# A change to a kernel

A Trainium2 kernel in raw Bass. Each change is traced through the code before it is run; then its result is given, and at the end why.

## The inputs

From the reference program:

~~~python
kernel_name = 'mk_decoder_preln_d2_seqx_r4_bdb4b0'
~~~

The reference program's inputs, by name, type and shape:

~~~text
x: float32 [32, 128, 256]
ctx_1024: float32 [32, 128, 256]
L0_attn_Wq: float32 [256, 256]
L0_attn_bq: float32 [256]
L0_attn_Wk: float32 [256, 256]
L0_attn_bk: float32 [256]
L0_attn_Wv: float32 [256, 256]
L0_attn_bv: float32 [256]
L0_xattn_W_Q: float32 [16, 256, 16]
L0_xattn_W_K: float32 [16, 256, 16]
L0_xattn_W_V: float32 [16, 256, 16]
L0_xattn_g_w: float32 [256, 256]
L0_xattn_g_b: float32 [256]
L0_xattn_out_w: float32 [256, 256]
L0_xattn_out_b: float32 [256]
L0_ffn_Wg: float32 [256, 8]
L0_ffn_W1: float32 [8, 256, 512]
L0_ffn_W2: float32 [8, 256, 512]
L0_ffn_W3: float32 [8, 512, 256]
L1_attn_omega_proj_w: float32 [2016, 256]
L1_attn_omega_proj_b: float32 [2016]
L1_attn_omega_out_w: float32 [256, 64]
L1_attn_omega_out_b: float32 [256]
L1_attn_vq_proj_in_w: float32 [64, 256]
L1_attn_vq_proj_in_b: float32 [64]
L1_attn_vq_proj_out_w: float32 [256, 64]
L1_attn_vq_proj_out_b: float32 [256]
L1_attn_codebook: float32 [64, 64]
L1_attn_omega_mix: float32 []
L1_attn_vq_mix: float32 []
L1_attn_norm_w: float32 [256]
L1_xattn_Wq: float32 [256, 256]
L1_xattn_bq: float32 [256]
L1_xattn_Wk: float32 [256, 16]
L1_xattn_bk: float32 [16]
L1_xattn_Wv: float32 [256, 16]
L1_xattn_bv: float32 [16]
L1_ffn_routing_W: float32 [8, 256]
L1_ffn_expert_bias: float32 [8]
L1_ffn_sW1: float32 [256, 128]
L1_ffn_sb1: float32 [128]
L1_ffn_sW2: float32 [128, 256]
L1_ffn_sb2: float32 [256]
L1_ffn_rW1: float32 [8, 256, 128]
L1_ffn_rb1: float32 [8, 128]
L1_ffn_rW2: float32 [8, 128, 256]
L1_ffn_rb2: float32 [8, 256]
~~~

## The kernel

This version passes the check below. Parts that the changes do not touch are left out, as marked.

~~~python
import concourse.bass as bass
from concourse import mybir
from contextlib import ExitStack
f32 = mybir.dt.float32
f16 = mybir.dt.float16
bf16 = mybir.dt.bfloat16
i32 = mybir.dt.int32
u32 = mybir.dt.uint32
ALU = mybir.AluOpType
ACT = mybir.ActivationFunctionType
AX = mybir.AxisListType.X
B, S, D = 32, 128, 256
P = 128
DC = D // P
GB = 4
GT = GB * S
NG = B // GB
LN_EPS = 1e-5
E = 8
ONES = 32
TERMS = ((0, 0), (0, 1), (1, 0))
NH, HD = 16, 16
# ... lines 23 to 26 left out
    def sb(self, name, shape, dt=f32):
        return self.scope.enter_context(self.nc.sbuf_tensor(self.prefix + name, shape, dt))
    def ps(self, name, shape, dt=f32):
        return self.scope.enter_context(self.nc.psum_tensor(self.prefix + name, shape, dt))
# ... lines 31 to 38 left out
def spread(ap, n):
    return ap.unsqueeze(2).broadcast_to((ap.shape[0], ap.shape[1], n))
def repeat(ap, n):
    return ap.unsqueeze(1).broadcast_to((ap.shape[0], n, ap.shape[1]))
# ... lines 43 to 45 left out
        self.apart, self.apart2, self.both, self.dev, self.devs, self.mean, self.ve = (
            c.sb("rs_" + n, [P, GB]) for n in "apart apart2 both dev devs mean ve".split())
# ... lines 48 to 69 left out
    def __init__(self, c, X, ident, power, turn, used, kept=None):
        self.X, self.ident, self.power, self.turn, self.used = X, ident, power, turn, used
# ... lines 72 to 76 left out
        self.xh = c.sb("xh", [P, DC, GT], f16)
        self.xl = c.sb("xl", [P, DC, GT], f16)
        self.rstd_done = c.sem("ln_rstd_done")
        self.xn_done = c.sem("ln_xn_done")
        self.turned = c.sem("ln_turned")
        self.xh_done = c.sem("xh_done")
        self.xl_done = c.sem("xl_done")
# ... lines 84 to 97 left out
    def transpose(self, pe, g):
        pe.wait_ge(self.xn_done, g * GB + GB)
        for dc in range(DC):
            for b in range(GB):
                last = pe.transpose(self.turn[:, dc, b * S:(b + 1) * S], self.row(g, b)[:, dc * P:(dc + 1) * P],
                                    self.ident[:, :])
        last.then_inc(self.turned, 1)
    def high(self, act, g, first=False):
        act.wait_ge(self.turned, g + 1)
        if not first:
            sem, per = self.used
            act.wait_ge(sem, g * per)
        act.activation(self.xh[:, :, :], self.turn[:, :, :], ACT.Copy).then_inc(self.xh_done, 1)
    def low(self, dve, g):
        dve.wait_ge(self.xh_done, g + 1)
        dve.tensor_tensor(self.xl[:, :, :], self.turn[:, :, :], self.xh[:, :, :], ALU.subtract)\
           .then_inc(self.xl_done, 1)
# ... lines 115 to 129 left out
        self.loaded = {n: c.sem("ahead_" + n) for n in self.sources}
    def held(self, name):
        at, views = 0, []
# ... lines 133 to 142 left out
        self.loaded, self.views, self.factor = ahead.loaded[name], ahead.held(name), factor
        self.parts = [(flat(hi[:]), flat(lo[:])) for hi, lo in parts]
        self.count = len(parts)
        self.high_done, self.low_done = c.sem("weights_high_done"), c.sem("weights_low_done")
    def high(self, act, which=None):
        act.wait_ge(self.loaded, 16 * self.count)
        for n in which or range(self.count):
            act.activation(self.parts[n][0], self.views[n], ACT.Copy, scale=self.factor).then_inc(self.high_done, 1)
    def low(self, dve, which=None):
        for n in which or range(self.count):
            dve.wait_ge(self.high_done, n + 1)
            dve.scalar_tensor_tensor(self.parts[n][1], self.views[n], self.factor, self.parts[n][0],
                                     ALU.mult, ALU.subtract).then_inc(self.low_done, 1)
class SplitLoaded:
    WIDE, RING = 2048, 2
# ... lines 158 to 165 left out
        self.loaded = [c.sem(f"loaded{i}") for i in range(self.RING)]
        self.high_done, self.low_done = c.sem("high_done"), c.sem("low_done")
    def stage(self, n):
        at = n % self.RING * self.WIDE
# ... lines 170 to 175 left out
    def high(self, act):
        for n, (src, hi, lo, factor) in enumerate(self.pieces):
            act.wait_ge(self.loaded[n % self.RING], 16 * (n // self.RING + 1))
            act.activation(hi, self.stage(n), ACT.Copy, scale=factor).then_inc(self.high_done, 1)
    def low(self, dve):
        for n, (src, hi, lo, factor) in enumerate(self.pieces):
            dve.wait_ge(self.high_done, n + 1)
            dve.scalar_tensor_tensor(lo, self.stage(n), factor, hi, ALU.mult, ALU.subtract).then_inc(self.low_done, 1)
def project_features(pe, out, weight, cols, moving, done=None):
    steps = [(dc, a, b) for dc in range(DC) for a, b in TERMS]
    for n, (dc, a, b) in enumerate(steps):
        last = pe.matmul(out, weight[a][:, dc, cols], moving[b][:, dc, :], start=(n == 0), stop=(n == len(steps) - 1))
    return last
def project_tokens(pe, out, weight, cols, still, tokens):
    steps = [(dc, a, b) for dc in range(DC) for a, b in TERMS]
    for n, (dc, a, b) in enumerate(steps):
        last = pe.matmul(out, still[a][:, dc, tokens], weight[b][:, dc, cols], start=(n == 0),
                         stop=(n == len(steps) - 1))
    return last
def softmax_attention(nc, sems, X, ident, power, A, ahead):
    SCALE = 16.0
    HALVES_SCALE = 256.0
    FEATURES = DC * GB
    with ExitStack() as scope:
        c = Core(nc, scope, sems, "a_")
        W = {n: [c.sb(f"w{n}{t}", [P, DC, D], f16) for t in range(2)] for n in "qkv"}
        split = SplitHeld(c, ahead, "softmax_attention", [W[n] for n in "qkv"], SCALE)
# ... lines 203 to 206 left out
        xh, xl = ([c.sb(f"{n}{i}", [P, DC, GT], f16) for i in range(2)] for n in ("xh", "xl"))
# ... lines 208 to 244 left out
        R, later, later_in = A["retention_W"], dict(zip(RETENTION, ahead.held("retention"))), ahead.loaded["retention"]
# ... lines 246 to 248 left out
        with nc.Block() as block:
# ... lines 250 to 469 left out
            def _(act):
# ... lines 471 to 482 left out
                def exp_k(g):
# ... lines 484 to 486 left out
                    for n in range(FEATURES):
                        act.activation(samples(ex["k"])[:, n, :], samples(pC)[:, n, :], ACT.Exp, bias=nb["k"][:, n:n + 1],
                                       scale=1.0 / SCALE).then_inc(s["kexp"], 1)
# ... lines 490 to 508 left out
                def piece_upper(w):
                    def work(n):
                        act.wait_ge(piece_in[w][n % 2], 16 * (n // 2 + 1))
                        if n >= 2:
                            act.wait_ge(piece_out[w][n % 2], 32 * (n // 2))
                        act.activation(ph[w][n % 2][:, :], pf[w][n % 2][:, :], ACT.Copy, scale=HALVES_SCALE)\
                           .then_inc(piece_high[w], 1)
                    return work
# ... lines 517 to 532 left out
                act.activation(bq16[ONES:ONES + 1, :], bq[ONES:ONES + 1, :], ACT.Copy, scale=SCALE).then_inc(s["bias_high"], 1)
# ... lines 534 to 560 left out
def starts(value, n):
    return isinstance(value, int) and value == n
def own_steps(dve, s):
    count = [0]
    def wait(n):
        count[0] += n
# ... lines 567 to 575 stand in the diff
    SCALE = 256.0
    HID = HIDDEN
    HC = HID // P
    with ExitStack() as scope:
        c = Core(nc, scope, sems, "m_")
        owner = c.sb("owner", [P, TILES], i32)
        fetch, deliver = c.sb("fetch", [P, BLOCKS], u32), c.sb("deliver", [P, BLOCKS], u32)
        W1, W2 = ([c.sb(f"w{n}{t}", [P, E, DC, HID], f16) for t in range(2)] for n in (1, 2))
        W3 = [c.sb(f"w3{t}", [P, E, HC, D], f16) for t in range(2)]
        weights = [(A["split_w"][i, t], flat(w[t][:])) for i, w in enumerate((W1, W2, W3)) for t in range(2)]
        with ExitStack() as routing:
            dispatch(nc, Core(nc, routing, sems, "mr_"), X, ident, power, A, ahead, SCALE, weights, owner, fetch,
                     deliver)
        with ExitStack() as tiles:
            expert_tiles(nc, Core(nc, tiles, sems, "mt_"), ahead.area, ident, W1, W2, W3, SCALE, HC, owner, fetch,
                         deliver, A["token_rows"], A["expert_results"], flat(A["L1_attn_Wp"]), A["omega_parts"])
def dispatch(nc, r, X, ident, power, A, ahead, SCALE, weights, owner, fetch, deliver):
    ROWS_RING = 3
    PAIR = 2 * GB
# ... lines 595 to 597 left out
    lower = r.sb("lower", [P, E * E])
    before, ones = r.sb("before", [P, P], f16), r.sb("ones", [P, P], f16)
    tile_start = r.sb("tile_start", [P, TILES])
# ... lines 601 to 603 left out
    apart, apart2, both, dev, devs, mean, ve, rstd, shift = (
        r.sb(n, [P, B]) for n in "apart apart2 both dev devs mean ve rstd shift".split())
    rows = [r.sb(f"rows{i}", [P, GB, D]) for i in range(ROWS_RING)]
    xh, xl = ([r.sb(f"{n}{i}", [P, DC, GT], f16) for i in range(2)] for n in ("xh", "xl"))
    low, val, first, masked, second, picked = (
        r.sb(n, [P, B, E]) for n in "low val first masked second picked".split())
    at = masked
    chosen16 = r.sb("chosen16", [P, B, E], f16)
    top, best, top2, best2, ex, tot = (r.sb(n, [P, B]) for n in "top best top2 best2 ex tot".split())
# ... lines 613 to 619 stand in the diff
    held = [r.sb(f"held{i}", [P, PER, 2, BLOCKS], f16) for i in range(2)]
    second_choice, kept, token, unused, target = (
        r.sb(n, [P, BLOCKS]) for n in "second_choice kept token unused target".split())
    turn = [r.ps(f"turn{i}", [P, DC, GT]) for i in range(2)]
    logits = r.ps("logits", [P, 512])[:, 0:B * E].rearrange("p (b e) -> p b e", e=E)
    counts = r.ps("counts", [P, 512])[:, 0:(B + 1) * E].rearrange("p (b e) -> p b e", e=E)
    inverse = r.ps("inverse", [P, 512])[:, 0:2 * BLOCKS].rearrange("p (a n) -> p a n", a=2)
# ... lines 627 to 633 left out
    with nc.Block() as block:
        @block.sync
        def _(sp):
            for t, n in ((tile_start, "tile_start"), (lanes, "lanes"), (turns, "turns"), (behind, "behind_expert")):
# ... lines 638 to 644 left out
        def _(pe):
            def transpose(g):
                pe.wait_ge(s["xn"], GB * (g + 1))
                if g >= 2:
                    pe.wait_ge(s["xl"], g - 1)
                for dc in range(DC):
                    for b in range(GB):
                        last = pe.transpose(turn[g % 2][:, dc, b * S:(b + 1) * S],
                                            rows[g % ROWS_RING][:, b, dc * P:(dc + 1) * P], ident[:, :])
                last.then_inc(s["turned"], 1)
# ... lines 655 to 668 left out
            pe.matmul(counts[:, 0:B, :], before[:, :], chosen16[:, :, :], start=True, stop=False,
                      skip_group_check=True)
# ... lines 671 to 683 left out
        def _(act):
            def norm(g):
# ... lines 686 to 689 left out
                for b in range(g * GB, g * GB + GB):
                    act.activation(rows[g % ROWS_RING][:, b % GB, :], X[:, b, :], ACT.Identity,
                                   scale=rstd[:, b:b + 1], bias=shift[:, b:b + 1]).then_inc(s["xn"], 1)
            def high(g):
                act.wait_ge(s["turned"], g + 1)
                if g >= 2:
                    act.wait_ge(s["logits_done"], g - 1)
                act.activation(xh[g % 2][:, :, :], turn[g % 2][:, :, :], ACT.Copy).then_inc(s["xh"], 1)
# ... lines 698 to 742 left out
        def _(dve):
            wait = own_steps(dve, s["step"])
            def step(instruction):
                instruction.then_inc(s["step"], 1)
                wait(1)
# ... lines 748 to 801 left out
            dve.tensor_reduce(top2[:, :], masked[:, :, :], AX, ALU.max).then_inc(s["top2_ready"], 1)
            dve.wait_ge(s["top2_ready"], 1)
            earliest(val, best2, second, masked, spread(top2[:, :], E))
            dve.tensor_tensor(chosen16[:, :, :], first[:, :, :], second[:, :, :], ALU.add).then_inc(s["chosen_ready"], 1)
            dve.wait_ge(s["exp"], 1)
            step(dve.tensor_scalar(tot[:, :], ex[:, :], 1.0, None, ALU.add))
            step(dve.reciprocal(part[:, 0, :], tot[:, :]))
            step(dve.tensor_tensor(part[:, 1, :], part[:, 0, :], ex[:, :], ALU.mult))
# ... lines 810 to 822 stand in the diff
            ROUND = 1.5 * 2.0 ** 23
            step(dve.tensor_scalar(block_f[:, :, :], slot_f[:, :, :], 1.0 / P, 0.5 / P - 0.5, ALU.mult, ALU.add))
            step(dve.tensor_scalar(block_f[:, :, :], block_f[:, :, :], ROUND, ROUND, ALU.add, ALU.subtract))
            step(dve.tensor_copy(block16[:, :], block_f[:, :, :].rearrange("p k b -> p (k b)")))
            step(dve.scalar_tensor_tensor(lane16[:, :], block_f[:, :, :].rearrange("p k b -> p (k b)"), -float(P),
                                          slot_f[:, :, :].rearrange("p k b -> p (k b)"), ALU.mult, ALU.add))
            for n in range(CHUNKS):
                mine = slice(n * PER, (n + 1) * PER)
                if n >= 2:
                    dve.wait_ge(s["inverted"], n - 1)
                dve.tensor_tensor(in_block[n % 2][:, :, :], repeat(lanes[:, 0:BLOCKS], PER),
                                  spread(block16[:, mine], BLOCKS), ALU.is_equal).then_inc(s["in_block"], 1)
                dve.tensor_tensor(in_lane[n % 2][:, :, :], repeat(lanes[:, :], PER),
                                  spread(lane16[:, mine], P), ALU.is_equal).then_inc(s["in_lane"], 1)
# ... lines 837 to 844 stand in the diff
            step(dve.tensor_scalar(second_choice[:, :], inverse[:, 1, :], 64.0, None, ALU.is_ge))
            step(dve.scalar_tensor_tensor(kept[:, :], second_choice[:, :], -64.0, inverse[:, 1, :], ALU.mult, ALU.add))
            step(dve.scalar_tensor_tensor(token[:, :], inverse[:, 0, :], float(B), kept[:, :], ALU.mult, ALU.add))
            step(dve.tensor_scalar(fetch[:, :], token[:, :], -1.0, 0.0, ALU.add, ALU.max))
            step(dve.scalar_tensor_tensor(unused[:, :], token[:, :], 0.0, spare[:, :], ALU.is_equal, ALU.mult))
            step(dve.scalar_tensor_tensor(target[:, :], second_choice[:, :], float(B * S), token[:, :], ALU.mult, ALU.add))
            step(dve.scalar_tensor_tensor(deliver[:, :], target[:, :], -1.0, unused[:, :], ALU.add, ALU.add))
def expert_tiles(nc, c, area, ident, W1, W2, W3, SCALE, HC, owner, fetch, deliver, rows,
                 results, omega, omega_parts):
    HALF = HC // 2
    BLK = TILE // P
# ... lines 856 to 862 stand in the diff
    sg, t_, h = ([area[:, (2 * n + i) * HALF * TILE:(2 * n + i + 1) * HALF * TILE].rearrange(
        "p (a t) -> p a t", a=HALF) for i in range(2)] for n in range(3))
# ... lines 865 to 879 stand in the diff
    with nc.Block() as block:
        @block.sync
        def _(sp):
            for n in range(len(pieces) + PIECES_IN_FLIGHT):
                if n >= PIECES_IN_FLIGHT:
                    m = n - PIECES_IN_FLIGHT
                    sp.wait_ge(piece_low, m + 1)
                    for t, half in enumerate((ph, pl)):
# ... lines 888 to 895 left out
        def _(pool):
# ... lines 897 to 911 stand in the diff
                gather(n)
            for n in range(TILES):
# ... lines 914 to 929 stand in the diff
            def up(n, p, half, e, first):
                pe.wait_ge(xl_done, n + 1)
                if not first:
                    pe.wait_ge(h_done, 2 * n - 1 + half)
                for ps, W, sem in ((pU, W1, u_done), (pV, W2, v_done)):
                    steps = [(dc, x, y) for dc in range(DC) for x, y in TERMS]
                    for j in range(HALF):
                        cols = slice((half * HALF + j) * P, (half * HALF + j + 1) * P)
# ... lines 938 to 941 left out
            def down(n, half, e, first):
                pe.wait_ge(hl_done, 2 * n + half + 1)
                if half == 0 and not first:
                    pe.wait_ge(y_copied, n)
                for j in range(HALF):
                    for a in range(BLK):
                        for m, (x, y) in enumerate(TERMS):
                            last = pe.matmul(pY[:, a, :], (hh, hl)[x][half][:, j, a * P:(a + 1) * P],
                                             W3[y][:, e, half * HALF + j, :],
# ... lines 951 to 976 stand in the diff
                    act.wait_ge(t_done, 2 * n - 1 + half)
                act.activation(sg[half][:, :, :], pU[half][:, :, :], ACT.Sigmoid, scale=1.0 / SCALE).then_inc(sg_done, 1)
            def hidden_high(n, half, first):
                act.wait_ge(h_done, 2 * n + half + 1)
                if not first:
                    act.wait_ge(down_done, 2 * n - 1 + half)
                act.activation(hh[half][:, :, :], h[half][:, :, :], ACT.Copy).then_inc(hh_done, 1)
            def result(n, k, p, old):
                act.wait_ge(down_done, 2 * n + 2)
# ... lines 986 to 991 stand in the diff
                if n >= PIECES_IN_FLIGHT:
                    act.wait_ge(piece_out[i], 32 * (n // PIECES_IN_FLIGHT))
                act.activation(ph[i][:, :], pf[i][:, :], ACT.Copy, scale=OMEGA_SCALE).then_inc(piece_high, 1)
            def step(n, k, p, age):
                sigmoid(n, 0, age == 0)
# ... lines 997 to 1018 stand in the diff
                    dve.wait_ge(hl_done, 2 * n - 1 + half)
                dve.tensor_tensor(t_[half][:, :, :], pU[half][:, :, :], sg[half][:, :, :], ALU.mult).then_inc(t_done, 1)
                dve.wait_ge(t_done, 2 * n + half + 1)
                dve.wait_ge(v_done, 2 * n + half + 1)
                dve.scalar_tensor_tensor(h[half][:, :, :], t_[half][:, :, :], 1.0 / SCALE / SCALE, pV[half][:, :, :],
                                         ALU.mult, ALU.mult).then_inc(h_done, 1)
            def hidden_low(n, half):
                dve.wait_ge(hh_done, 2 * n + half + 1)
                dve.tensor_tensor(hl[half][:, :, :], h[half][:, :, :], hh[half][:, :, :], ALU.subtract)\
                   .then_inc(hl_done, 1)
# ... lines 1029 to 1038 stand in the diff
                dve.scalar_tensor_tensor(pl[i][:, :], pf[i][:, :], OMEGA_SCALE, ph[i][:, :], ALU.mult, ALU.subtract)\
# ... lines 1040 to 1048 stand in the diff
    RET = QK * QK * SCALE
    UNIT = 4
    UNITS = GB * NH // UNIT
    ROWS = 3 * HD
    HALVES = 3
# ... lines 1054 to 1060 left out
    with ExitStack() as scope:
        c = Core(nc, scope, sems, "r_")
        W = A["retention_W"]
# ... lines 1064 to 1074 left out
        stored = {n: [c.sem(f"{n}_stored{i}") for i in range(2)] for n in "qk"}
        loaded = {n: [c.sem(f"{n}_loaded{i}") for i in range(HALVES)] for n in "qk"}
# ... lines 1077 to 1079 left out
        rows = c.sb("bias_rows", [P, 2 * D], f16)
# ... lines 1081 to 1084 left out
        xh, xl = (c.sb(n, [P, DC, GT], f16) for n in ("xh", "xl"))
        ch, cl = ([c.sb(f"{n}{i}", [P, DC, GT], f16) for i in range(2)] for n in ("ch", "cl"))
        turned = {n: c.sb(n + "turned", [P, DC, GT]) for n in "qk"}
# ... lines 1088 to 1090 left out
        split = {n: c.sb(n + "split", [P, 2, DC, GT], f16) for n in "qk"}
# ... lines 1092 to 1107 left out
        def whole(t):
            return t[:, :, :, :].rearrange("p h b t -> p (h b t)").bitcast(f32)
# ... lines 1110 to 1280 left out
                def step(t):
                    n = unit(t, 0)
                    if n is not None:
                        score(n)
                    m = sample(t, 2)
                    if m is not None:
                        weigh(m)
                    m = sample(t, 5)
                    if m is not None:
                        unturn(m)
                    for a in range(2):
                        for at, work in ((-42, project_k), (-38, turn_rows), (-30, project_gate), (-28, project_q),
                                         (-24, project_v), (28, turn_gated), (32, project_out)):
                            g = due(t, at + a)
                            if g is not None:
                                work(g, a)
# ... lines 1297 to 1313 left out
                    dve.tensor_tensor(xl[:, :, :], turning(g)[:, :, :], xh[:, :, :], ALU.subtract).then_inc(s["xl"], 1)
# ... lines 1315 to 1403 left out
                def high(n, g):
                    act.wait_ge(s[n + "_added"], DC * (g + 1))
                    if g > 0:
                        act.wait_ge(stored[n][(g - 1) % 2], 64 * ((g - 1) // 2 + 1))
                    act.activation(split[n][:, 0, :, :], turned[n][:, :, :], ACT.Copy).then_inc(s[n + "h"], 1)
# ... lines 1409 to 1543 left out
    base = (np.arange(0, HD, 2, dtype=f) + f(0.4 * HD)) / f(1.4 * HD)
    powers = (np.arange(-(S // 2), S - S // 2, dtype=f) / f(512.0))[:, None]
    scale = base[None, :] ** powers
# ... lines 1547 to 1560 left out
def lie_rotation(nc, sems, X, ident, power, A, ahead):
    PSCALE, HSCALE, GSCALE, WSCALE = 16.0, 64.0, 16.0, 256.0
    PAIR = 2 * GB
    HALF = B // 2
# ... lines 1565 to 1572 left out
        apart, apart2, both, dev, mean, ve, rstd, shift = (
            c.sb(n, [P, B]) for n in "apart apart2 both dev mean ve rstd shift".split())
# ... lines 1575 to 1590 left out
        at = 3 * WIDE
        for n, rows, width in (("vq", B, LD), ("vsq", B, LD), ("csq", CODES, LD), ("bo2", B, D), ("vnorm", B, LD), ("cnorm", CODES, LD), ("vT", LD, B),
                               ("cT", LD, CODES), ("sc", B, CODES), ("eq", B, CODES), ("val", B, CODES), ("hot", B, CODES),
                               ("hotT", CODES, B), ("dif", B, LD), ("vqo", B, LD), ("vqoT", LD, B), ("sh1", B, D),
                               ("shifted", B, D), ("shift16_0", B, D // 2), ("shift16_1", B, D // 2)):
# ... lines 1596 to 1618 left out
        pV = banks[3][:, 512:1024]
# ... lines 1620 to 1622 left out
        pY = [banks[n][:, :].rearrange("p (b d) -> p b d", b=GB) for n in (1, 2)]
# ... lines 1624 to 1764 left out
                def high(g):
                    act.wait_ge(s["turned"], g + 1)
                    act.activation(hT[0][:, g * GT:(g + 1) * GT], pT[:, g % 2, :], ACT.Copy).then_inc(s["high"], 1)
# ... lines 1768 to 1841 left out
                wait = own_steps(dve, s["step"])
                def step(ins):
                    ins.then_inc(s["step"], 1)
                    wait(1)
# ... lines 1846 to 1880 left out
                def low(g):
                    tokens = each(g * GT, GT)
                    dve.wait_ge(s["high"], g + 1)
                    dve.tensor_tensor(hT[1][:, tokens], pT[:, g % 2, :], hT[0][:, tokens], ALU.subtract)\
                       .then_inc(s["low"], 1)
# ... lines 1886 to 2018 left out
def one_key_attention(nc, sems, X, ident, power, A, ahead):
    SCALE = 256.0
# ... lines 2021 to 2025 left out
    RING = 8
# ... lines 2027 to 2040 left out
    with ExitStack() as scope:
# ... lines 2042 to 2045 left out
        split = SplitHeld(c, ahead, "mqa", [Wq, Wk, Wv], SCALE)
# ... lines 2047 to 2063 left out
        xh, xl = (c.sb(n, [P, DC, GT], f16) for n in ("xh", "xl"))
# ... lines 2065 to 2068 left out
        rows = c.sb("bias_rows", [P, width], f16)
# ... lines 2070 to 2084 left out
        PAIR = 2 * GB
# ... lines 2086 to 2104 left out
        def whole(t):
            return t[:, :, :, :].rearrange("p c b t -> p (c b t)").bitcast(f32)
# ... lines 2107 to 2385 left out
                def low(g, dc):
                    dve.wait_ge(s["xh"], DC * g + dc + 1)
                    dve.tensor_tensor(xl[:, dc, :], pP[:, dc, :], xh[:, dc, :], ALU.subtract).then_inc(s["xl"], 1)
# ... lines 2389 to 2431 left out
                wait = own_steps(dve, e["step"])
# ... lines 2433 to 2666 left out
                def step(i, u):
                    g = due(i, u, -48)
                    if g is not None:
                        power_of_var(g)
                    if (i, u) == (NG - 2, 5):
                        pool.wait_ge(e["ve"], 1)
                        pool.tensor_tensor(e_rstd[:, :], e_ve[:, :], power[:, 0:PAIR], ALU.pow).then_inc(e["rstd"], 1)
                    m = sample(i, u, ADD_AT)
                    if m is not None:
                        add(m)
# ... lines 2677 to 2679 left out
def moe_silu(nc, sems, X, ident, power, A, ahead):
    SCALE = 256.0
    TINY = 1e-30
    N = E + 1
    RING = 3
    PAIR = 2 * GB
# ... lines 2686 to 2689 left out
    CF = 64
# ... lines 2691 to 2696 left out
    with ExitStack() as scope:
        c = Core(nc, scope, sems, "s_")
        r = Core(nc, scope, sems, "sr_")
        pU = [c.ps(f"pU{i}", [P, GT]) for i in range(RING)]
        pY = c.ps("pY", [P, GB, D])
        turn = r.ps("turn", [P, DC, GT])
# ... lines 2703 to 2710 left out
        W1 = [c.sb(f"w1{t}", [P, N, DC, P], f16) for t in range(2)]
        W2 = [c.sb(f"w2{t}", [P, N, D], f16) for t in range(2)]
# ... lines 2713 to 2721 left out
        hh, hl = ([c.sb(f"{n}{i}", [P, GT], f16) for i in range(RING)] for n in ("hh", "hl"))
        stat = r.sb("stat", [P, B, 6])
        apart, apart2, both, dev, devs, mean, ve, rstd, shift = (
            r.sb(n, [P, B]) for n in "apart apart2 both dev devs mean ve rstd shift".split())
        rows = [r.sb(f"rows{i}", [P, GB, D]) for i in range(2)]
        lg, ab, ex, u, um, ln, lnt, quo, l1p, l1px, pos, sp, act_, picked, val, first, masked, second, chosen = (
            r.sb(n, [P, PAIR, E]) for n in "lg ab ex u um ln lnt quo l1p l1px pos sp act picked val first masked second "
                                           "chosen".split())
# ... lines 2730 to 2732 left out
        parts = r.sb("parts", [P, PAIR, CF], f16)
        share_out = r.sb("share_out", [PAIR * E, P])
        split = SplitHeld(c, ahead, "moe_silu", [Wg, W1, W2, b2], SCALE)
# ... lines 2736 to 2741 left out
        u_done, h_done, hc_done, hh_done, hl_done, down_done, y_added, stored = (
            c.sem(n) for n in "u_done h_done hc_done hh_done hl_done down_done y_added stored".split())
# ... lines 2744 to 2750 left out
        with nc.Block() as block:
# ... lines 2752 to 2800 left out
                def transpose(g):
                    pe.wait_ge(s["xn"], GB * (g - 1))
                    if g > 2:
                        pe.wait_ge(s["xl"], g - 2)
                    for dc in range(DC):
                        for b in range(GB):
                            last = pe.transpose(turn[:, dc, b * S:(b + 1) * S], rows[g % 2][:, b, dc * P:(dc + 1) * P],
                                                ident[:, :])
                    last.then_inc(s["turned"], 1)
# ... lines 2810 to 2840 left out
                def down(k):
                    g, j = divmod(k, N)
                    pe.wait_ge(hl_done, k + 1)
                    if j == N - 1:
                        pe.wait_ge(s["cf"], g + 1)
                    for b in range(GB):
                        if j == 0 and g > 0 and b % 2 == 0:
                            pe.wait_ge(y_added, 2 * g - 1 + b // 2)
                        for n, (x, y) in enumerate(TERMS):
                            last = pe.matmul(pY[:, b, :], (hh, hl)[x][k % RING][:, b * S:(b + 1) * S], W2[y][:, j, :],
                                             start=(j == 0 and n == 0 and b % 2 == 0), stop=False, skip_group_check=True)
                        if j == N - 1:
                            at = (g * GB + b) * S
                            last = pe.matmul(pY[:, b, :], cfT[:, at:at + S], b2_rows[0:CF, :], start=False, stop=False,
                                             skip_group_check=True)
                    last.then_inc(down_done, 1)
# ... lines 2857 to 2914 left out
                def high(k):
                    act.wait_ge(hc_done, k + 1)
                    if k >= RING:
                        act.wait_ge(down_done, k - RING + 1)
                    act.activation(hh[k % RING][:, :], hc[k % RING][:, :], ACT.Copy).then_inc(hh_done, 1)
# ... lines 2920 to 2940 left out
            def _(dve):
                wait = own_steps(dve, s["step"])
                def step(instruction):
                    instruction.then_inc(s["step"], 1)
                    wait(1)
# ... lines 2946 to 3038 left out
                def low(k):
                    dve.wait_ge(hh_done, k + 1)
                    if k >= RING:
                        dve.wait_ge(down_done, k - RING + 1)
                    dve.tensor_tensor(hl[k % RING][:, :], hc[k % RING][:, :], hh[k % RING][:, :], ALU.subtract)\
                       .then_inc(hl_done, 1)
# ... lines 3045 to 3078 left out
def load_input(nc, sems, X, ident, power, zeros, A, ahead, first):
    with ExitStack() as scope:
# ... lines 3081 to 3083 left out
        with nc.Block() as block:
            @block.sync
            def _(sp):
                for h, landed in enumerate(x_in):
                    sp.dma_start(X[:, h * X_PART:(h + 1) * X_PART, :],
                                 A["x"][:, h * X_PART:(h + 1) * X_PART, :]).then_inc(landed, 16)
# ... lines 3090 to 3101 left out
def decoder(nc, A, out, stages):
    with ExitStack() as whole:
        c = Core(nc, whole, [], "")
        X = c.sb("X", [P, B, D])
# ... lines 3106 to 3108 left out
                "lie": lie_rotation, "mqa": one_key_attention, "moe_silu": moe_silu}
        sems = []
# ... lines 3111 to 3117 stand in the diff
        A["split_w"] = nc.dram_tensor("split_w", (3, 2, P, E * DC * HIDDEN), f16, kind="Internal").ap()
        A["ctx_parts"] = nc.dram_tensor("ctx_parts", (2, NG, P, DC * GT), f16, kind="Internal").ap()
# ... lines 3120 to 3138 left out
def layout(inputs):
# ... lines 3140 to 3150 left out
            d[f"L0_attn_b{n}"] = columns(a[f"L0_attn_b{n}"])
    d["L0_ffn_Wg"] = rows(a["L0_ffn_Wg"])
# ... lines 3153 to 3159 stand in the diff
    d["behind_expert"] = (E - np.arange(E)).astype(np.float32)
    d["spare"] = np.ascontiguousarray((2 * B * S + 1 + np.arange(BLOCKS * P)).reshape(BLOCKS, P).T.astype(np.float32))
# ... lines 3162 to 3207 left out
    low = np.arange(P) // (3 * E) % 2 == 1
# ... lines 3209 to 3222 left out
~~~

## The check

Each version is built for the chip and then run in the instruction-level simulator with its race detector on. The run must end, and the outputs must be finite and agree with the reference within bounds. A version can fail by a data race, a semaphore race, a deadlock, NaN or inf, wrong values, a read of memory that it has not written, or a refusal by the build. The simulator fills memory that was never written with NaN and refuses most reads of bytes that still belong to an earlier tile.

## Change 1, to the kernel above

~~~diff
--- before.py
+++ after.py
@@ -567,9 +567,12 @@
         dve.wait_ge(s, count[0])
     return wait
 TILE = 2 * P
-TILES = (2 * B * S + E * (TILE - 1)) // TILE
+FULL = -(-(2 * B * S - E * (TILE - 1)) // TILE)
+REST = 2 * B * S - FULL * TILE
+SMALL = (REST + E * (P - 1)) // P
+TILES = FULL + SMALL
 STEPS = B * S // TILE
-BLOCKS = TILES * TILE // P
+BLOCKS = FULL * TILE // P + SMALL
 CHUNKS = 4
 HIDDEN = 512
 def moe_swiglu(nc, sems, X, ident, power, A, ahead):
@@ -613,7 +616,10 @@
     slot_f, block_f = r.sb("slot_f", [P, 2, B]), r.sb("block_f", [P, 2, B])
     block16, lane16 = r.sb("block16", [P, 2 * B], f16), r.sb("lane16", [P, 2 * B], f16)
     more, ahead_of = r.sb("more", [P, E, STEPS]), r.sb("ahead_of", [P, E, E])
-    total, need, need_before, base = (r.sb(n, [P, E]) for n in "total need need_before base".split())
+    total, full, small, in_full, left, small_base, jump = (
+        r.sb(n, [P, E]) for n in "total full small in_full left small_base jump".split())
+    edges = r.sb("edges", [P, 2, E])
+    past = r.sb("past", [P, B, E])
     passed, owner_f = r.sb("passed", [P, TILES, E - 1]), r.sb("owner_f", [P, TILES])
     in_lane = [r.sb(f"in_lane{i}", [P, PER, P], f16) for i in range(2)]
     in_block = [r.sb(f"in_block{i}", [P, PER, BLOCKS], f16) for i in range(2)]
@@ -810,13 +816,27 @@
             dve.wait_ge(s["masks"], 2)
             dve.wait_ge(s["counted"], 1)
             step(dve.tensor_copy(total[:, :], counts[:, B, :]))
-            step(dve.tensor_tensor(more[:, :, :], spread(total[:, :], STEPS), repeat(tile_start[:, 0:STEPS], E), ALU.is_gt))
-            step(dve.tensor_reduce(need[:, :], more[:, :, :], AX, ALU.add))
-            step(dve.tensor_tensor(ahead_of[:, :, :], lower[:, :].rearrange("p (e f) -> p e f", e=E),
-                                   repeat(need[:, :], E), ALU.mult))
-            step(dve.tensor_reduce(need_before[:, :], ahead_of[:, :, :], AX, ALU.add))
-            step(dve.tensor_scalar(base[:, :], need_before[:, :], float(TILE), None, ALU.mult))
-            step(dve.tensor_tensor(at[:, :, :], counts[:, 0:B, :], repeat(base[:, :], B), ALU.add))
+            triangle = lower[:, :].rearrange("p (e f) -> p e f", e=E)
+            step(dve.tensor_tensor(more[:, :, :], spread(total[:, :], STEPS), repeat(tile_start[:, 1:STEPS + 1], E), ALU.is_ge))
+            step(dve.tensor_reduce(full[:, :], more[:, :, :], AX, ALU.add))
+            step(dve.tensor_tensor(ahead_of[:, :, :], triangle, repeat(full[:, :], E), ALU.mult))
+            step(dve.tensor_reduce(edges[:, 0, :], ahead_of[:, :, :], AX, ALU.add))
+            step(dve.tensor_tensor(edges[:, 1, :], edges[:, 0, :], full[:, :], ALU.add))
+            step(dve.tensor_scalar(edges[:, :, :], edges[:, :, :], float(FULL), float(TILE), ALU.min, ALU.mult))
+            step(dve.tensor_tensor(in_full[:, :], edges[:, 1, :], edges[:, 0, :], ALU.subtract))
+            step(dve.scalar_tensor_tensor(left[:, :], total[:, :], float(FULL * TILE), in_full[:, :], ALU.add, ALU.subtract))
+            parts = REST // P
+            step(dve.tensor_tensor(more[:, :, 0:parts], spread(left[:, :], parts),
+                                   repeat(tile_start[:, FULL:FULL + parts], E), ALU.is_gt))
+            step(dve.tensor_reduce(small[:, :], more[:, :, 0:parts], AX, ALU.add))
+            step(dve.tensor_tensor(ahead_of[:, :, :], triangle, repeat(small[:, :], E), ALU.mult))
+            step(dve.tensor_reduce(small_base[:, :], ahead_of[:, :, :], AX, ALU.add))
+            step(dve.tensor_scalar(small_base[:, :], small_base[:, :], float(P), float(FULL * TILE), ALU.mult, ALU.add))
+            step(dve.tensor_tensor(jump[:, :], small_base[:, :], edges[:, 1, :], ALU.subtract))
+            step(dve.tensor_tensor(past[:, :, :], counts[:, 0:B, :], repeat(in_full[:, :], B), ALU.is_ge))
+            step(dve.tensor_tensor(past[:, :, :], past[:, :, :], repeat(jump[:, :], B), ALU.mult))
+            step(dve.tensor_tensor(at[:, :, :], counts[:, 0:B, :], repeat(edges[:, 0, :], B), ALU.add))
+            step(dve.tensor_tensor(at[:, :, :], at[:, :, :], past[:, :, :], ALU.add))
             for k, one in enumerate((first, second)):
                 step(dve.tensor_tensor(picked[:, :, :], at[:, :, :], one[:, :, :], ALU.mult))
                 step(dve.tensor_reduce(slot_f[:, k, :], picked[:, :, :], AX, ALU.add))
@@ -837,8 +857,9 @@
                 dve.wait_ge(s["in_block"], n + 1)
                 dve.tensor_tensor(held[n % 2][:, :, 1, :], in_block[n % 2][:, :, :], spread(turns[:, mine], BLOCKS),
                                   ALU.mult).then_inc(s["held_turn"], 1)
-            step(dve.tensor_tensor(passed[:, :, :], spread(tile_start[:, :], E - 1), repeat(base[:, 1:E], TILES),
-                                   ALU.is_ge))
+            for tiles, bounds in ((slice(0, FULL), edges[:, 0, 1:E]), (slice(FULL, TILES), small_base[:, 1:E])):
+                step(dve.tensor_tensor(passed[:, tiles, :], spread(tile_start[:, tiles], E - 1),
+                                       repeat(bounds, tiles.stop - tiles.start), ALU.is_ge))
             step(dve.tensor_reduce(owner_f[:, :], passed[:, :, :], AX, ALU.add))
             step(dve.tensor_copy(owner[:, :], owner_f[:, :]))
             dve.wait_ge(s["inverted"], CHUNKS)
@@ -856,7 +877,7 @@
     INPUTS = 4
     turn = c.ps("turn", [P, DC, TILE])
     pU, pV = ([c.ps(f"{n}{i}", [P, HALF, TILE]) for i in range(2)] for n in ("pU", "pV"))
-    pY = c.ps("pY", [P, BLK, D])
+    pY, pY2 = (c.ps(n, [P, BLK, D]) for n in ("pY", "pY2"))
     xin = [c.sb(f"xin{i}", [P, BLK, D]) for i in range(INPUTS)]
     yout = [c.sb(f"yout{i}", [P, BLK, D]) for i in range(2)]
     xh, xl = ([c.sb(f"{n}{i}", [P, DC, TILE], f16) for i in range(2)] for n in ("xh", "xl"))
@@ -865,15 +886,24 @@
     hh, hl = ([c.sb(f"{n}{i}", [P, HALF, TILE], f16) for i in range(2)] for n in ("hh", "hl"))
     loaded = [c.sem(f"loaded{i}") for i in range(INPUTS)]
     stored = [c.sem(f"stored{i}") for i in range(2)]
-    (turned, xh_done, xl_done, u_done, v_done, sg_done, t_done, h_done, hh_done, hl_done, down_done, y_copied) = (
+    (turned, xh_done, xl_done, u_done, v_done, sg_done, t_done, h_done, hh_done, hl_done, down_done, y_copied,
+     h_turned) = (
         c.sem(n) for n in "turned xh_done xl_done u_done v_done sg_done t_done h_done hh_done hl_done down_done "
-                          "y_copied".split())
+                          "y_copied h_turned".split())
     OMEGA_SCALE, WIDE, PIECES_IN_FLIGHT, FIRST_PIECE, TILES_PER_PIECE = 16.0, 1024, 2, 3, 4
     pieces = [slice(at, at + WIDE) for at in range(0, omega.shape[1], WIDE)]
     pf = [c.sb(f"pf{i}", [P, WIDE]) for i in range(PIECES_IN_FLIGHT)]
     ph, pl = ([c.sb(f"{n}{i}", [P, WIDE], f16) for i in range(PIECES_IN_FLIGHT)] for n in ("ph", "pl"))
     piece_in, piece_out = ([c.sem(f"{n}{i}") for i in range(PIECES_IN_FLIGHT)] for n in ("piece_in", "piece_out"))
     piece_high, piece_low = c.sem("piece_high"), c.sem("piece_low")
+    def blocks(n):
+        return [2 * n, 2 * n + 1] if n < FULL else [FULL * BLK + n - FULL]
+    def landed(n, ring):
+        return 16 * sum(len(blocks(m)) for m in range(n % ring, n + 1, ring))
+    def items(n):
+        return 2 * (n + 1) if n < FULL else 2 * FULL + n - FULL + 1
+    def whole(t):
+        return t[:, :, :].rearrange("p a t -> p (a t)")
     def piece_due(n):
         i, rest = divmod(n - FIRST_PIECE, TILES_PER_PIECE)
         return i if rest == 0 and 0 <= i < len(pieces) else None
@@ -897,15 +927,13 @@
             def gather(n):
                 if n >= INPUTS:
                     pool.wait_ge(turned, n - INPUTS + 1)
-                for a in range(BLK):
-                    at = n * BLK + a
+                for a, at in enumerate(blocks(n)):
                     pool.indirect_dma_start(xin[n % INPUTS][:, a, :], None, rows[:, :],
                                             bass.IndirectOffsetOnAxis(ap=fetch[:, at:at + 1], axis=0))\
                         .then_inc(loaded[n % INPUTS], 16)
             def scatter(n):
                 pool.wait_ge(y_copied, n + 1)
-                for a in range(BLK):
-                    at = n * BLK + a
+                for a, at in enumerate(blocks(n)):
                     pool.indirect_dma_start(results[:, :], bass.IndirectOffsetOnAxis(ap=deliver[:, at:at + 1], axis=0),
                                             yout[n % 2][:, a, :], None).then_inc(stored[n % 2], 16)
             for n in range(INPUTS):
@@ -914,16 +942,16 @@
                 scatter(n)
                 if n + INPUTS < TILES:
                     gather(n + INPUTS)
-            for i in range(2):
-                pool.wait_ge(stored[i], 16 * BLK * len(range(i, TILES, 2)))
+            for n in (TILES - 2, TILES - 1):
+                pool.wait_ge(stored[n % 2], landed(n, 2))
         @block.tensor
         def _(pe):
             def transpose(n):
-                pe.wait_ge(loaded[n % INPUTS], 16 * BLK * (n // INPUTS + 1))
+                pe.wait_ge(loaded[n % INPUTS], landed(n, INPUTS))
                 if n > 0:
                     pe.wait_ge(xl_done, n)
                 for dc in range(DC):
-                    for a in range(BLK):
+                    for a in range(len(blocks(n))):
                         last = pe.transpose(turn[:, dc, a * P:(a + 1) * P], xin[n % INPUTS][:, a, dc * P:(dc + 1) * P],
                                             ident[:, :])
                 last.then_inc(turned, 1)
@@ -951,26 +979,70 @@
                                              start=half == 0 and j == 0 and a == 0 and m == 0, stop=False,
                                              skip_group_check=True)
                 last.then_inc(down_done, 1)
+            def up_small(n, e):
+                k = n - FULL
+                q = 2 * FULL + k
+                pe.wait_ge(xl_done, n + 1)
+                pe.wait_ge(h_done, q - 1)
+                if k >= 2:
+                    pe.wait_ge(hl_done, q - 1)
+                for ps, W, sem in ((pU, W1, u_done), (pV, W2, v_done)):
+                    steps = [(dc, x, y) for dc in range(DC) for y, x in TERMS]
+                    for m, (dc, x, y) in enumerate(steps):
+                        last = pe.matmul(whole(ps[k % 2]), (xh, xl)[y][n % 2][:, dc, 0:P], W[x][:, e, dc, :], start=(m == 0),
+                                         stop=(m == len(steps) - 1))
+                    last.then_inc(sem, 1)
+            def turn_hidden(n):
+                k = n - FULL
+                pe.wait_ge(h_done, 2 * FULL + k + 1)
+                for j in range(HC):
+                    at = slice(j * P, (j + 1) * P)
+                    last = pe.transpose(whole(pU[k % 2])[:, at], whole(h[k % 2])[:, at], ident[:, :])
+                last.then_inc(h_turned, 1)
+            def down_small(n, e):
+                k = n - FULL
+                pe.wait_ge(hl_done, 2 * FULL + k + 1)
+                pe.wait_ge(y_copied, max(n - 1, FULL))
+                for j in range(HC):
+                    for m, (x, y) in enumerate(TERMS):
+                        last = pe.matmul((pY, pY2)[k % 2][:, 0, :], whole((hh, hl)[x][k % 2])[:, j * P:(j + 1) * P], W3[y][:, e, j, :],
+                                         start=j == 0 and m == 0, stop=False, skip_group_check=True)
+                last.then_inc(down_done, 1)
             transpose(0)
             before = None
-            for n in range(TILES):
+            for n in range(FULL):
                 e = pe.value_load(owner[0:1, n:n + 1], min_val=0, max_val=E - 1)
                 up(n, n % 2, 0, e, n == 0)
                 if n > 0:
                     down(n - 1, 1, before, False)
-                if n + 1 < TILES:
-                    transpose(n + 1)
+                transpose(n + 1)
                 up(n, n % 2, 1, e, n == 0)
                 down(n, 0, e, n == 0)
                 before = e
-            down(TILES - 1, 1, before, False)
+            second = None
+            for n in range(FULL, TILES):
+                e = pe.value_load(owner[0:1, n:n + 1], min_val=0, max_val=E - 1)
+                up_small(n, e)
+                if n == FULL:
+                    down(FULL - 1, 1, before, False)
+                else:
+                    turn_hidden(n - 1)
+                if n + 1 < TILES:
+                    transpose(n + 1)
+                if n >= FULL + 2:
+                    down_small(n - 2, second)
+                second, before = before, e
+            turn_hidden(TILES - 1)
+            down_small(TILES - 2, second)
+            down_small(TILES - 1, before)
         @block.scalar
         def _(act):
             def high(n, p, old):
+                wide = P * len(blocks(n))
                 act.wait_ge(turned, n + 1)
                 if old:
-                    act.wait_ge(v_done, 2 * n - 2)
-                act.activation(xh[p][:, :, :], turn[:, :, :], ACT.Copy).then_inc(xh_done, 1)
+                    act.wait_ge(v_done, items(n - 2))
+                act.activation(xh[p][:, :, 0:wide], turn[:, :, 0:wide], ACT.Copy).then_inc(xh_done, 1)
             def sigmoid(n, half, first):
                 act.wait_ge(u_done, 2 * n + half + 1)
                 if not first:
@@ -986,6 +1058,22 @@
                 if old:
                     act.wait_ge(stored[p], 16 * BLK * k)
                 act.activation(yout[p][:, :, :], pY[:, :, :], ACT.Copy, scale=1.0 / SCALE).then_inc(y_copied, 1)
+            def sigmoid_small(n):
+                k = n - FULL
+                q = 2 * FULL + k
+                act.wait_ge(u_done, q + 1)
+                act.wait_ge(t_done, q - 1)
+                act.activation(sg[k % 2][:, :, :], pU[k % 2][:, :, :], ACT.Sigmoid, scale=1.0 / SCALE).then_inc(sg_done, 1)
+            def hidden_high_small(n):
+                k = n - FULL
+                act.wait_ge(h_turned, k + 1)
+                act.wait_ge(down_done, 2 * FULL + k - 1)
+                act.activation(hh[k % 2][:, :, :], pU[k % 2][:, :, :], ACT.Copy).then_inc(hh_done, 1)
+            def result_small(n):
+                k = n - FULL
+                act.wait_ge(down_done, 2 * FULL + k + 1)
+                act.wait_ge(stored[n % 2], landed(n - 2, 2))
+                act.activation(yout[n % 2][:, 0, :], (pY, pY2)[k % 2][:, 0, :], ACT.Copy, scale=1.0 / SCALE).then_inc(y_copied, 1)
             def piece_upper(n):
                 i = n % PIECES_IN_FLIGHT
                 act.wait_ge(piece_in[i], 16 * (n // PIECES_IN_FLIGHT + 1))
@@ -997,22 +1085,37 @@
                 hidden_high(n, 0, age == 0)
                 if age > 0:
                     result(n - 1, k - 1 + p, 1 - p, not starts(n, 1) and not starts(n, 2))
-                if not starts(n, TILES - 1):
-                    high(n + 1, 1 - p, age > 0)
+                high(n + 1, 1 - p, age > 0)
                 sigmoid(n, 1, age == 0)
                 hidden_high(n, 1, age == 0)
             nc.scalar.preload_act_table(ACT.Sigmoid)
             high(0, 0, False)
-            for n in range(TILES):
+            for n in range(FULL):
                 step(n, n // 2, n % 2, min(n, 2))
                 if piece_due(n) is not None:
                     piece_upper(piece_due(n))
-            result(TILES - 1, (TILES - 1) // 2, 0, True)
+            for n in range(FULL, TILES):
+                sigmoid_small(n)
+                if n == FULL:
+                    result(FULL - 1, (FULL - 1) // 2, (FULL - 1) % 2, True)
+                else:
+                    hidden_high_small(n - 1)
+                if n + 1 < TILES:
+                    high(n + 1, (n + 1) % 2, True)
+                if n >= FULL + 2:
+                    result_small(n - 2)
+                if piece_due(n) is not None:
+                    piece_upper(piece_due(n))
+            hidden_high_small(TILES - 1)
+            result_small(TILES - 2)
+            result_small(TILES - 1)
         @block.vector
         def _(dve):
             def low(n, p):
+                wide = P * len(blocks(n))
                 dve.wait_ge(xh_done, n + 1)
-                dve.tensor_tensor(xl[p][:, :, :], turn[:, :, :], xh[p][:, :, :], ALU.subtract).then_inc(xl_done, 1)
+                dve.tensor_tensor(xl[p][:, :, 0:wide], turn[:, :, 0:wide], xh[p][:, :, 0:wide], ALU.subtract)\
+                   .then_inc(xl_done, 1)
             def gate(n, half, first):
                 dve.wait_ge(sg_done, 2 * n + half + 1)
                 if not first:
@@ -1029,10 +1132,24 @@
             def step(n, k, p, age):
                 gate(n, 0, age == 0)
                 hidden_low(n, 0)
-                if not starts(n, TILES - 1):
-                    low(n + 1, 1 - p)
+                low(n + 1, 1 - p)
                 gate(n, 1, age == 0)
                 hidden_low(n, 1)
+            def gate_small(n):
+                k = n - FULL
+                q, i = 2 * FULL + k, k % 2
+                dve.wait_ge(sg_done, q + 1)
+                dve.wait_ge(hl_done, q - 1)
+                dve.tensor_tensor(t_[i][:, :, :], pU[i][:, :, :], sg[i][:, :, :], ALU.mult).then_inc(t_done, 1)
+                dve.wait_ge(t_done, q + 1)
+                dve.wait_ge(v_done, q + 1)
+                dve.scalar_tensor_tensor(h[i][:, :, :], t_[i][:, :, :], 1.0 / SCALE / SCALE, pV[i][:, :, :], ALU.mult,
+                                         ALU.mult).then_inc(h_done, 1)
+            def hidden_low_small(n):
+                k = n - FULL
+                dve.wait_ge(hh_done, 2 * FULL + k + 1)
+                dve.tensor_tensor(hl[k % 2][:, :, :], pU[k % 2][:, :, :], hh[k % 2][:, :, :], ALU.subtract)\
+                   .then_inc(hl_done, 1)
             def piece_lower(n):
                 i = n % PIECES_IN_FLIGHT
                 dve.wait_ge(piece_high, n + 1)
@@ -1040,9 +1157,17 @@
                    .then_inc(piece_low, 1)
             low(0, 0)
             for n in range(TILES):
-                step(n, n // 2, n % 2, min(n, 2))
+                if n < FULL:
+                    step(n, n // 2, n % 2, min(n, 2))
+                else:
+                    gate_small(n)
+                    if n > FULL:
+                        hidden_low_small(n - 1)
+                    if n + 1 < TILES:
+                        low(n + 1, (n + 1) % 2)
                 if piece_due(n - 1) is not None:
                     piece_lower(piece_due(n - 1))
+            hidden_low_small(TILES - 1)
 def retention(nc, sems, X, ident, power, A, ahead):
     SCALE = 256.0
     QK = 16.0
@@ -3111,7 +3236,7 @@
         zeros = c.sb("zeros", [P, D])
         part = c.sb("part", [P, 2, B])
         A = dict(A, out=out, token_parts=part, zeros=zeros[:, :])
-        for n, rows in (("token_rows", B * S), ("expert_results", 2 * B * S + TILES * TILE)):
+        for n, rows in (("token_rows", B * S), ("expert_results", 2 * B * S + BLOCKS * P)):
             A[n] = nc.dram_tensor(n, (rows, D), f32, kind="Internal").ap()
         for n in "qk":
             A[n + "_bounce"] = nc.dram_tensor(n + "_bounce", (2, 2, NH, DC, HD // 2, GT), f16, kind="Internal").ap()
@@ -3153,7 +3278,7 @@
     for n in ("W1", "W2", "W3"):
         w = a[f"L0_ffn_{n}"]
         d[f"L0_ffn_{n}"] = np.ascontiguousarray(w.reshape(E, w.shape[1] // P, P, -1).transpose(2, 0, 1, 3))
-    d["tile_start"] = (np.arange(TILES) * TILE).astype(np.float32)
+    d["tile_start"] = np.concatenate([np.arange(FULL) * TILE, FULL * TILE + np.arange(SMALL) * P]).astype(np.float32)
     d["lanes"] = np.arange(P).astype(np.float16)
     d["place"] = np.arange(P).astype(np.float32)[:, None]
     d["turns"] = (np.arange(B)[None, :] + 1 + 64 * np.arange(2)[:, None]).reshape(-1).astype(np.float16)
~~~

### Trace

1. Hunks in order.
- Constants: FULL = ceil((8192 − 2040)/256) = 25, REST = 1792, SMALL = (1792 + 1016)//128 = 21, TILES = 46, BLOCKS = 71 (was 78), STEPS = 16.
- New SBUF tiles `full small in_full left small_base jump edges past`.
- Slot arithmetic on DVE rewritten.
- `passed` written in two slices.
- New PSUM tensor `pY2`.
- Semaphore `h_turned`; helpers `blocks landed items whole`.
- gather, scatter, final `stored` waits, `transpose` use `blocks`/`landed`.
- PE, ACT, DVE: small-tile functions and loops; `high`/`low` narrowed to `wide`.
- `expert_results` rows; `tile_start` table.

2. PSUM. `turn` [2,256] f32, `pU`×2, `pV`×2, `pY` are 2 KiB each: 6 banks; `pY2` makes 7 of 8. `whole(ps[k%2])` is 512 f32, one bank, so the `up_small` output is legal. Its moving operand `W[x][:, e, dc, :]` has 512 columns; the stationary is 128 tokens. Pairs (W x, act y) = (0,0),(1,0),(0,1). The transposes in `turn_hidden` take f32 `h` and write f32 `pU`. ACT and DVE each read one PSUM tensor.

3. Slot arithmetic. `full` = floor(total/256) from `tile_start[1:17]` = 256..4096, inside the full part of the table. `edges` holds prefix sums clipped at 25, times 256. The sum of `full` is at least (8192 − 2040)/256 = 24.03, so at least 25; all full tiles are filled and the leftovers total 1792. `left` = total + 6400 − in_full, compared `is_gt` with `tile_start[25:39]` = 6400 + 128j, j < 14, giving ceil(leftover/128) ≤ 14; `more[:, :, 0:14]` fits 16. The sum of `small` is at most 21. For count ≥ in_full: slot = edges0 + count + small_base − edges1 = small_base + (count − in_full), as intended. `owner` counts bounds ≤ tile start, which skips empty experts; unused small tiles get owner 7. Every new tile is written by a `step` before it is read. `past` and `at` (alias of `masked`) are updated in place. `spare` tops at 8193 + 9087, minus 1 = 17279, the last of 17280 rows. The use of `pieces` is unchanged, and its indices still reach n < 46.

4. DMA counts. `blocks(25)` = [50], `blocks(45)` = [70]. `landed(25,4)` sums m = 1,5,..,21 (2 each) and 25 (1): 16·13 = 208, matching gathers. Could a later gather fill the count? gather(n+4) waits `turned ≥ n+1`, after the wait of transpose(n). `result(24,12,0,True)` waits `stored[0] ≥ 384` = tiles 0..22. `result_small(25)` waits `landed(23,2)` = 384; `result_small(26)` `landed(24,2)` = 416. Consistent.

5. Counter values. After full tiles u, v, sg, t, h, hh, hl, down reach 50; small k brings each to 51+k, since every engine handles k in order. `y_copied` is n+1 after tile n. `high(n)` waits `v_done ≥ items(n−2)`: high(26) → 50, high(27) → items(25) = 51, the last reader of `xh[1]`. `xl` is covered through `xh_done`.

6. Deadlock? PE order: up_small(25), down(24,1), transpose(26); up_small(26), turn_hidden(25), transpose(27); up_small(27), turn_hidden(26), transpose(28), down_small(25). ACT n=27: sigmoid(27), hhs(26), high(28), result_small(25). DVE n=27: gate(27), hls(26), low(28).
- up_small(27), q=52: `hl_done ≥ 51` from hls(25), DVE trip 26, needing hhs(25), needing turn_hidden(25), earlier on PE. `xl_done ≥ 28` from low(27), trip 26.
- hhs(k) waits `down_done ≥ 49+k`: k=2 needs down_small(25), issued in PE trip 27; hhs(27) is in ACT trip 28.
- down_small(27) waits `y_copied ≥ 26`, result_small(25), ACT trip 27. down_small(25), (26) wait 25.
- transpose(n+1) in PE trip n needs gather(n+1), placed on Pool after scatter(n−3), needing result_small(n−3) from ACT trip n−1 and down_small(n−3) from PE trip n−1. Satisfied; INPUTS = 4 is exactly enough.
- Tail: turn_hidden(45), down_small(44), (45) match hhs(45), hls(45). No cycle.

7. `pU[k%2]` reuse. up_small k=0 waits `h_done ≥ 49`: gate(24,0) done, so ACT sigmoid and DVE reads of `pU[0]`, `pV[0]` are finished. k=1 waits 50, likewise for half 1. k≥2 waits `hl_done ≥ 49+k`, hls(k−2), which itself waited on hhs(k−2). turn_hidden waits `h_done ≥ 51+k`; that instruction issued after `t_done ≥ q+1`, which followed `sg_done`. ACT then DVE read `pU` in sequence by `hh_done`. The Trainium skill, "PSUM — Partial Sum Buffer", warns that two engines on one bank collide, reads included; each pair here has a semaphore between.

8. `pY`, `pY2`. down_small k=0 waits `y_copied ≥ 25`, result(24) done. k≥2 waits n−1, result of n−2, same bank. `start=True` on the first matmul clears the bits, and result_small reads only `[:, 0, :]`, which was written. scatter reads only `yout[:, 0, :]`.

9. SBUF reuse.
- `sg[i]`: sigmoid_small waits `t_done ≥ q−1`, the reader two back; k=0 gives 49, gate(24,0).
- `t_[i]`: gate_small writes it after the same-engine read by the `h` op of k−2. It waits `sg_done ≥ q+1` → `u_done` → up_small's `h_done ≥ q−1`. Ordered through PE and ACT.
- `h[i]`: k=0 waits `hl_done ≥ 49`, hidden_low(24,0), itself after hidden_high. k≥2: `hl_done ≥ q−1` → hhs(k−2) → `h_turned`, so the PE transpose has read `h`.
- `hh[i]`: PE reader covered by `down_done ≥ 49+k`: k=0 down(24,0), k=1 down(24,1). The DVE reader hls(k−2) is covered since that down waited on `hl_done`.
- `hl[i]`: written after `hh_done ≥ 51+k`, which followed the same `down_done` wait.
- `turn`: transpose(n) waits `xl_done ≥ n`; `high`/`low` read only 0:128, freshly written.

10. Layout. After turn_hidden, `whole(pU)[:, j·128..]` holds hidden chunk j on partitions and tokens on columns; down_small uses `whole(hh)[:, j*P:(j+1)*P]` against `W3[y][:, e, j, :]`. Experts: trip 25 sets second = e24, before = e25; trip 26 second = e25; trip 27 down_small(25, e25). Tail: second = e44, before = e45. Correct. Three loaded `e` values are now live; the Trainium skill does not say how many PE registers exist, and the count of `value_load` rises from 39 to 46. `whole(h[i])` on an `area` view regroups contiguous axes. The routing SBUF shrinks with BLOCKS; `past` adds 1 KiB.

11. No fault follows from the printed lines. The riskiest new access is up_small overwriting `pU[k%2]` after the transposed hidden state was read, closed by `pe.wait_ge(hl_done, q - 1)`. Remaining risk is at build time: 46 `value_load` calls. The forecast is a pass.

Verdict before the run: it passes the check (chance of passing: 77 in 100).

### Result

The version passed the check. It also gave the right result on a Trainium2 chip.

## Why change 1 passed

A near version failed with a data race:

~~~text
PsumBankConflict: PSUM bank conflict (core 0): PE WRITE(mt_pY) and the earlier Activation READ(mt_pY) both use PSUM bank 5, partitions 0-31, and nothing orders them: the earlier instruction is Activation instruction #722 and engine PE is only synchronized with Activation instructions through #721.
Prior Instruction I-15789 : ACT Activation wait:S[mt_stored0]>=544 out=[dt.float32@mt_yout0_set:[[512, 128], [1, 256]]] in=[dt.float32@mt_pY_set+256:[[512, 128], [1, 256]], 0, 0.00390625, 0] func=ActivationFunctionType.Copy  update:S[mt_y_copied]++1
[cut]
~~~

From that version to this one:

~~~diff
--- before.py
+++ after.py
@@ -878,5 +878,5 @@
     turn = c.ps("turn", [P, DC, TILE])
     pU, pV = ([c.ps(f"{n}{i}", [P, HALF, TILE]) for i in range(2)] for n in ("pU", "pV"))
-    pY = c.ps("pY", [P, BLK, D])
+    pY, pY2 = (c.ps(n, [P, BLK, D]) for n in ("pY", "pY2"))
     xin = [c.sb(f"xin{i}", [P, BLK, D]) for i in range(INPUTS)]
     yout = [c.sb(f"yout{i}", [P, BLK, D]) for i in range(2)]
@@ -1006,5 +1006,5 @@
                 for j in range(HC):
                     for m, (x, y) in enumerate(TERMS):
-                        last = pe.matmul(pY[:, k % 2, :], whole((hh, hl)[x][k % 2])[:, j * P:(j + 1) * P], W3[y][:, e, j, :],
+                        last = pe.matmul((pY, pY2)[k % 2][:, 0, :], whole((hh, hl)[x][k % 2])[:, j * P:(j + 1) * P], W3[y][:, e, j, :],
                                          start=j == 0 and m == 0, stop=False, skip_group_check=True)
                 last.then_inc(down_done, 1)
@@ -1074,5 +1074,5 @@
                 act.wait_ge(down_done, 2 * FULL + k + 1)
                 act.wait_ge(stored[n % 2], landed(n - 2, 2))
-                act.activation(yout[n % 2][:, 0, :], pY[:, k % 2, :], ACT.Copy, scale=1.0 / SCALE).then_inc(y_copied, 1)
+                act.activation(yout[n % 2][:, 0, :], (pY, pY2)[k % 2][:, 0, :], ACT.Copy, scale=1.0 / SCALE).then_inc(y_copied, 1)
             def piece_upper(n):
                 i = n % PIECES_IN_FLIGHT
~~~

The tightest place is the output bank of the small tiles. `down_small` waits only `pe.wait_ge(y_copied, max(n - 1, FULL))`, the copy of tile n−2, so PE may write tile n while ACT still reads tile n−1. The rule is in the Trainium skill, "PSUM — Partial Sum Buffer": two engines in one bank × quadrant collide even on disjoint columns.

The near version alternated `pY[:, k % 2, :]`, two 256-column halves of one 2 KiB tensor, bank 5 in the message. The ACT read waits `mt_stored0>=544` = 416 + 8·16 = `landed(40, 2)`, so it is `result_small(42)`: k = 17, offset `+256`, `yout0`. The message is cut; the writer is likely `down_small(43)`, which waits `y_copied ≥ 42`, while that read raises it to 43.

Earlier trips were likely ordered through Pool: `transpose(n + 1)` precedes `down_small(n - 2)` and waits for gather(n+1), issued after scatter(n−3) waited for the copy of tile n−3. Trip 45 has no transpose.

`(pY, pY2)[k % 2][:, 0, :]` puts neighbouring tiles in separate banks. `down_small(43)` writes `pY` while tile 42 is read from `pY2`, and the wait covers tile 41, the last reader of `pY`.

The trace in hindsight. Step 8 decided it: for k ≥ 2 the wait on `y_copied ≥ n−1` is the copy of tile n−2 from the same bank, and step 2's count of 7 banks left room for `pY2`. Step 8 did not state that the read of tile n−1 can overlap and is safe through the separate bank. Step 11 ranked `pU` as riskiest, while the near version failed on `pY`.

The result settles the doubts on 46 `value_load` calls and three live `e` values. Step 3 rested on left-out lines for the contents of `lower` and `counts` and for the number of `pieces`.

To carry over. When a change double-buffers a matmul output in PSUM and the writer waits only for the reader two tiles back, check that the two slots lie in different banks, not in two column halves of one. Check the last trips separately, where an ordering carried by a prefetch drops away.
